# Software pipelining of a DLRM tower: layer-3 placement, cross-tile transposes, last-tile order, and the SP/GpSimd split of the final pair loads

A Trainium2 kernel in raw Bass, reviewed for correctness before it was run.

## The reference

~~~python
import numpy as np
import jax
import jax.numpy as jnp
def _softmax(x, axis=-1):
    return jax.nn.softmax(x, axis=axis)
def _gelu(x):
    return jax.nn.gelu(x, approximate=True)
def _silu(x):
    return jax.nn.silu(x)
def _sigmoid(x):
    return jax.nn.sigmoid(x)
def _layernorm(x, axis=-1, eps=1e-05):
    m = jnp.mean(x, axis=axis, keepdims=True)
    v = jnp.var(x, axis=axis, keepdims=True)
    return (x - m) / jnp.sqrt(v + eps)
def _scatter_add(tgt, idx, src, axis=0):
    return tgt.at[idx].add(src)
def _segment_sum(src, seg, n):
    return jax.ops.segment_sum(src, seg, n)
kernel_name = 'mk_dlrm_tower_d1_rec_r8_80fd6e'
def setup_inputs(seed: int=0):
    np.random.seed(seed)
    _w = jnp.asarray
    def _rec_inputs():
        import jax
        import jax.numpy as jnp
        _tk = jax.random.key(seed)
        dense_ctx = jax.random.normal(jax.random.fold_in(_tk, 190), (2048, 16), jnp.float32)
        ids = jnp.stack([jax.random.randint(jax.random.fold_in(_tk, 200 + f), (2048,), 0, v, jnp.int32) for f, v in enumerate([12500, 1250, 12500, 12500, 1250, 1000, 1000, 125000, 1000, 1000, 1000, 1000, 1000, 1250, 1000, 1000, 12500, 1000, 1250, 1000, 1250, 1000, 12500, 12500, 1000, 12500, 1000])], axis=1)
        tbl_0 = 0.05 * jax.random.normal(jax.random.fold_in(_tk, 500 + 0), (12500, 128), jnp.float32)
        tbl_1 = 0.05 * jax.random.normal(jax.random.fold_in(_tk, 500 + 1), (1250, 128), jnp.float32)
        tbl_2 = 0.05 * jax.random.normal(jax.random.fold_in(_tk, 500 + 2), (12500, 128), jnp.float32)
        tbl_3 = 0.05 * jax.random.normal(jax.random.fold_in(_tk, 500 + 3), (12500, 128), jnp.float32)
        tbl_4 = 0.05 * jax.random.normal(jax.random.fold_in(_tk, 500 + 4), (1250, 128), jnp.float32)
        tbl_5 = 0.05 * jax.random.normal(jax.random.fold_in(_tk, 500 + 5), (1000, 128), jnp.float32)
        tbl_6 = 0.05 * jax.random.normal(jax.random.fold_in(_tk, 500 + 6), (1000, 128), jnp.float32)
        tbl_7 = 0.05 * jax.random.normal(jax.random.fold_in(_tk, 500 + 7), (125000, 128), jnp.float32)
        tbl_8 = 0.05 * jax.random.normal(jax.random.fold_in(_tk, 500 + 8), (1000, 128), jnp.float32)
        tbl_9 = 0.05 * jax.random.normal(jax.random.fold_in(_tk, 500 + 9), (1000, 128), jnp.float32)
        tbl_10 = 0.05 * jax.random.normal(jax.random.fold_in(_tk, 500 + 10), (1000, 128), jnp.float32)
        tbl_11 = 0.05 * jax.random.normal(jax.random.fold_in(_tk, 500 + 11), (1000, 128), jnp.float32)
        tbl_12 = 0.05 * jax.random.normal(jax.random.fold_in(_tk, 500 + 12), (1000, 128), jnp.float32)
        tbl_13 = 0.05 * jax.random.normal(jax.random.fold_in(_tk, 500 + 13), (1250, 128), jnp.float32)
        tbl_14 = 0.05 * jax.random.normal(jax.random.fold_in(_tk, 500 + 14), (1000, 128), jnp.float32)
        tbl_15 = 0.05 * jax.random.normal(jax.random.fold_in(_tk, 500 + 15), (1000, 128), jnp.float32)
        tbl_16 = 0.05 * jax.random.normal(jax.random.fold_in(_tk, 500 + 16), (12500, 128), jnp.float32)
        tbl_17 = 0.05 * jax.random.normal(jax.random.fold_in(_tk, 500 + 17), (1000, 128), jnp.float32)
        tbl_18 = 0.05 * jax.random.normal(jax.random.fold_in(_tk, 500 + 18), (1250, 128), jnp.float32)
        tbl_19 = 0.05 * jax.random.normal(jax.random.fold_in(_tk, 500 + 19), (1000, 128), jnp.float32)
        tbl_20 = 0.05 * jax.random.normal(jax.random.fold_in(_tk, 500 + 20), (1250, 128), jnp.float32)
        tbl_21 = 0.05 * jax.random.normal(jax.random.fold_in(_tk, 500 + 21), (1000, 128), jnp.float32)
        tbl_22 = 0.05 * jax.random.normal(jax.random.fold_in(_tk, 500 + 22), (12500, 128), jnp.float32)
        tbl_23 = 0.05 * jax.random.normal(jax.random.fold_in(_tk, 500 + 23), (12500, 128), jnp.float32)
        tbl_24 = 0.05 * jax.random.normal(jax.random.fold_in(_tk, 500 + 24), (1000, 128), jnp.float32)
        tbl_25 = 0.05 * jax.random.normal(jax.random.fold_in(_tk, 500 + 25), (12500, 128), jnp.float32)
        tbl_26 = 0.05 * jax.random.normal(jax.random.fold_in(_tk, 500 + 26), (1000, 128), jnp.float32)
        _rk = jax.random.fold_in(_tk, 7)
        W_top1 = 0.0161733 * jax.random.normal(jax.random.fold_in(_tk, 801), (3823, 512), jnp.float32)
        W_top2 = 0.0441942 * jax.random.normal(jax.random.fold_in(_tk, 802), (512, 256), jnp.float32)
        W_top3 = 0.0625 * jax.random.normal(jax.random.fold_in(_tk, 803), (256, 1), jnp.float32)
        b_top1 = jnp.zeros((512,), jnp.float32)
        b_top2 = jnp.zeros((256,), jnp.float32)
        return (dense_ctx, ids, tbl_0, tbl_1, tbl_2, tbl_3, tbl_4, tbl_5, tbl_6, tbl_7, tbl_8, tbl_9, tbl_10, tbl_11, tbl_12, tbl_13, tbl_14, tbl_15, tbl_16, tbl_17, tbl_18, tbl_19, tbl_20, tbl_21, tbl_22, tbl_23, tbl_24, tbl_25, tbl_26, W_top1, b_top1, W_top2, b_top2, W_top3)
    dense_ctx, ids, tbl_0, tbl_1, tbl_2, tbl_3, tbl_4, tbl_5, tbl_6, tbl_7, tbl_8, tbl_9, tbl_10, tbl_11, tbl_12, tbl_13, tbl_14, tbl_15, tbl_16, tbl_17, tbl_18, tbl_19, tbl_20, tbl_21, tbl_22, tbl_23, tbl_24, tbl_25, tbl_26, W_top1, b_top1, W_top2, b_top2, W_top3 = _rec_inputs()
    def _L0_rec_setup():
        import jax, jax.numpy as jnp
        import numpy as np
        NUM_FEATURES = 27
        FEATURE_DIM = 128
        BATCH = 2048
        _TRIU_I, _TRIU_J = np.triu_indices(NUM_FEATURES, k=1)
        key = jax.random.key(seed)
        embeddings = jax.random.normal(key, (BATCH, NUM_FEATURES, FEATURE_DIM), dtype=jnp.float32)
        return {'embeddings': embeddings}
    _L0_rec_all = _L0_rec_setup()
    _L0_rec_in = {k: v for k, v in _L0_rec_all.items() if k in ()}
    del _L0_rec_all
    return {'dense_ctx': dense_ctx, 'ids': ids, 'tbl_0': tbl_0, 'tbl_1': tbl_1, 'tbl_2': tbl_2, 'tbl_3': tbl_3, 'tbl_4': tbl_4, 'tbl_5': tbl_5, 'tbl_6': tbl_6, 'tbl_7': tbl_7, 'tbl_8': tbl_8, 'tbl_9': tbl_9, 'tbl_10': tbl_10, 'tbl_11': tbl_11, 'tbl_12': tbl_12, 'tbl_13': tbl_13, 'tbl_14': tbl_14, 'tbl_15': tbl_15, 'tbl_16': tbl_16, 'tbl_17': tbl_17, 'tbl_18': tbl_18, 'tbl_19': tbl_19, 'tbl_20': tbl_20, 'tbl_21': tbl_21, 'tbl_22': tbl_22, 'tbl_23': tbl_23, 'tbl_24': tbl_24, 'tbl_25': tbl_25, 'tbl_26': tbl_26, 'W_top1': W_top1, 'b_top1': b_top1, 'W_top2': W_top2, 'b_top2': b_top2, 'W_top3': W_top3}
def reference(dense_ctx, ids, tbl_0, tbl_1, tbl_2, tbl_3, tbl_4, tbl_5, tbl_6, tbl_7, tbl_8, tbl_9, tbl_10, tbl_11, tbl_12, tbl_13, tbl_14, tbl_15, tbl_16, tbl_17, tbl_18, tbl_19, tbl_20, tbl_21, tbl_22, tbl_23, tbl_24, tbl_25, tbl_26, W_top1, b_top1, W_top2, b_top2, W_top3):
    import jax
    import jax.numpy as jnp
    def _L0_rec_ref(embeddings):
        import jax, jax.numpy as jnp
        import numpy as np
        NUM_FEATURES = 27
        FEATURE_DIM = 128
        BATCH = 2048
        _TRIU_I, _TRIU_J = np.triu_indices(NUM_FEATURES, k=1)
        B = embeddings.shape[0]
        interactions = jnp.einsum('bfd,bgd->bfg', embeddings, embeddings)
        flat_interactions = interactions[:, _TRIU_I, _TRIU_J]
        flat_embeddings = embeddings.reshape(B, -1)
        return jnp.concatenate([flat_embeddings, flat_interactions], axis=1)
    e = jnp.stack([tbl_0[ids[:, 0]], tbl_1[ids[:, 1]], tbl_2[ids[:, 2]], tbl_3[ids[:, 3]], tbl_4[ids[:, 4]], tbl_5[ids[:, 5]], tbl_6[ids[:, 6]], tbl_7[ids[:, 7]], tbl_8[ids[:, 8]], tbl_9[ids[:, 9]], tbl_10[ids[:, 10]], tbl_11[ids[:, 11]], tbl_12[ids[:, 12]], tbl_13[ids[:, 13]], tbl_14[ids[:, 14]], tbl_15[ids[:, 15]], tbl_16[ids[:, 16]], tbl_17[ids[:, 17]], tbl_18[ids[:, 18]], tbl_19[ids[:, 19]], tbl_20[ids[:, 20]], tbl_21[ids[:, 21]], tbl_22[ids[:, 22]], tbl_23[ids[:, 23]], tbl_24[ids[:, 24]], tbl_25[ids[:, 25]], tbl_26[ids[:, 26]]], axis=1)
    z = _L0_rec_ref(e)
    z = z.reshape(z.shape[0], -1)
    h = jnp.concatenate([z, dense_ctx], axis=1)
    h = jnp.maximum(h @ W_top1 + b_top1, 0.0)
    h = jnp.maximum(h @ W_top2 + b_top2, 0.0)
    y = h @ W_top3
    return y
_drawn_inputs = setup_inputs
def setup_inputs(seed=0):
    import zlib
    import numpy as np
    out = dict(_drawn_inputs(seed))
    spreads = {'b_top1': (0.0, 0.1), 'b_top2': (0.0, 0.1)}
    factors = {}
    for name, (base, spread) in spreads.items():
        noise = np.random.default_rng([zlib.crc32(name.encode()), seed]).standard_normal(out[name].shape)
        drawn = base * np.exp(spread * noise) if base else spread * noise
        out[name] = jnp.asarray(drawn.astype(out[name].dtype))
    for name, factor in factors.items():
        out[name] = (out[name] * factor).astype(out[name].dtype)
    return out
~~~

## The kernel before

This version passed the check below.

~~~python
from contextlib import ExitStack
import concourse.bass as bass
from concourse import mybir
F32 = mybir.dt.float32
F32R = mybir.dt.float32r
I32 = mybir.dt.int32
ACT = mybir.ActivationFunctionType
ALU = mybir.AluOpType
P = 128
def pair_layout(features, ctx_rows):
    deltas = (features - 1) // 2
    per_chunk = features // 3
    first_pair = features * P
    first_ctx = first_pair + features * (features - 1) // 2
    room = P - per_chunk * deltas
    ctx_in_chunk = [min(room, ctx_rows), ctx_rows - min(room, ctx_rows), 0]
    rows, taken = [], 0
    for c in range(3):
        rows.append([first_ctx + taken + k for k in range(ctx_in_chunk[c])])
        taken += ctx_in_chunk[c]
        for i in range(c * per_chunk, (c + 1) * per_chunk):
            for delta in range(1, deltas + 1):
                a, b = sorted((i, (i + delta) % features))
                rows[c].append(first_pair + a * features - a * (a + 1) // 2 + b - a - 1)
    return rows, ctx_in_chunk
def dlrm_tower(nc, ids, tables, ctx_t, w_dense, w_pairs, b1_t, w2, b2, w3, eye, out):
    B, NF = ids.shape
    D = tables[0].shape[1]
    HID1 = w_dense.shape[1]
    HID2 = w2.shape[1]
    TILES = B // P
    CTX = ctx_t.shape[0]
    assert D == P and B % P == 0 and TILES % 2 == 0 and NF % 3 == 0 and NF % 2 == 1
    assert HID1 == 512 and HID2 <= 512 and HID1 % P == 0
    pair_rows, ctx_in_chunk = pair_layout(NF, CTX)
    DELTAS = (NF - 1) // 2
    ROWS_I = NF // 3
    K_PAIR = [len(r) for r in pair_rows]
    CHUNKS = NF + 3
    C1 = HID1 // P
    QUADS = [list(range(f, min(f + 4, NF))) for f in range(0, NF, 4)]
    NQ = len(QUADS)
    QUARTERS = 4
    SLOTS = P // QUARTERS
    GROUPS = P // QUARTERS
    NB = 2
    BATCH_G = GROUPS // NB
    WRAP = DELTAS
    WIDE = NF + WRAP
    STAGES = 4
    ids_t = ids.rearrange("(t p) f -> t p f", p=P)
    out_t = out.rearrange("(t p) o -> t p o", p=P)
    pairs_d = nc.dram_tensor("pairs_dram", [QUARTERS, SLOTS, WIDE, GROUPS], F32, kind="Internal")
    pairs_rows = pairs_d.ap().rearrange("s r c g -> (s r) c g")
    with ExitStack() as ctx:
        def sb(name, shape, dt=F32):
            return ctx.enter_context(nc.sbuf_tensor(name, shape, dt))
        def pb(name, shape):
            return ctx.enter_context(nc.psum_tensor(name, shape, F32))
        def sem(name):
            return ctx.enter_context(nc.semaphore(name))
        w1_high = sb("w1_high", [P, CHUNKS, HID1], F32R)
        w1_low = sb("w1_low", [P, CHUNKS, HID1], F32R)
        w2_high = sb("w2_high", [P, C1, HID2], F32R)
        w2_low = sb("w2_low", [P, C1, HID2], F32R)
        b1_sb = sb("b1_sb", [P, C1])
        b2_rows = sb("b2_rows", [P, HID2])
        w3_rows = sb("w3_rows", [P, HID2])
        identity = sb("identity", [P, P])
        w_stage = sb("w_stage", [P, STAGES, HID1])
        idx = sb("idx", [P, 2, NF], I32)
        gathered = sb("gathered", [P, NF, D])
        emb = sb("emb", [P, P, NF])
        emb_high = sb("emb_high", [P, NF, P], F32R)
        emb_low = sb("emb_low", [P, NF, P], F32R)
        emb_high_f32 = emb_high[:].bitcast(F32)
        prod = sb("prod", [P, NF, GROUPS])
        inter = sb("inter", [P, 3, P])
        inter_high = sb("inter_high", [P, 3, P], F32R)
        inter_low = sb("inter_low", [P, 3, P], F32R)
        inter_high_f32 = inter_high[:].bitcast(F32)
        hid1 = sb("hid1", [P, HID1])
        hid1_t = hid1[:].rearrange("p (c b) -> p c b", c=C1)
        hid1_high = sb("hid1_high", [P, C1, P], F32R)
        hid1_low = sb("hid1_low", [P, C1, P], F32R)
        hid1_high_f32 = hid1_high[:].bitcast(F32)
        hid2 = sb("hid2", [P, HID2])
        y = sb("y", [P, 2, 1])
        p_hid1 = [pb(f"p_hid1_{k}", [P, HID1]) for k in range(2)]
        p_quad = [pb(f"p_quad_{k}", [P, 4, P]) for k in range(2)]
        p_prod = [pb(f"p_prod_{k}", [P, 512]) for k in range(2)]
        p_hid1_t = pb("p_hid1_t", [P, C1, P])
        p_hid2 = pb("p_hid2", [P, 512])
        consts_loaded = sem("consts_loaded")
        w_loaded = [sem(f"w_loaded_{k}") for k in range(STAGES)]
        ids_loaded = [sem(f"ids_loaded_{k}") for k in range(2)]
        quad_gathered = [sem(f"quad_gathered_{q}") for q in range(NQ)]
        prod_stored = sem("prod_stored")
        pairs_loaded = sem("pairs_loaded")
        last_pairs_loaded = sem("last_pairs_loaded")
        y_stored = sem("y_stored")
        quads_free = sem("quads_free")
        steps_reached = sem("steps_reached")
        quad_transposed = sem("quad_transposed")
        quad_used = sem("quad_used")
        prod_bank_done = sem("prod_bank_done")
        hid1_done = sem("hid1_done")
        hid1_transposed = sem("hid1_transposed")
        hid2_done = sem("hid2_done")
        w_high_done = sem("w_high_done")
        quad_copied = sem("quad_copied")
        prod_copied_act = sem("prod_copied_act")
        inter_high_done = sem("inter_high_done")
        hid1_relu_done = sem("hid1_relu_done")
        hid1_high_done = sem("hid1_high_done")
        zeroed = sem("zeroed")
        w_low_done = sem("w_low_done")
        quad_low_done = sem("quad_low_done")
        prod_copied_dve = sem("prod_copied_dve")
        inter_low_done = sem("inter_low_done")
        hid1_copied = sem("hid1_copied")
        hid1_low_done = sem("hid1_low_done")
        hid2_step = sem("hid2_step")
        y_ready = sem("y_ready")
        def wait(eng, s, value, carrier=None):
            if not isinstance(value, int) or value > 0:
                eng.wait_ge(s, value)
                if carrier is not None and not isinstance(value, int):
                    eng.sem_inc(carrier, 1)
        W1_CHUNKS = [("w1", c, P if c < NF else K_PAIR[c - NF]) for c in range(CHUNKS)]
        W2_PAIRS = [("w2", c, P) for c in range(0, C1, 2)]
        STAGED = W1_CHUNKS + W2_PAIRS
        pair_base = [sum(K_PAIR[:c]) for c in range(3)]
        PAIR_DMAS = 3 * QUARTERS + sum(1 for n in ctx_in_chunk if n)
        STORES = 2
        CONSTS = 4
        def product_copy(b):
            src = p_prod[b][:, 0:BATCH_G * NF].rearrange("p (g c) -> p g c", c=NF)
            return prod[:, :, b * BATCH_G:(b + 1) * BATCH_G].rearrange("p c g -> p g c"), src
        def load_pairs(eng, quarters, loaded):
            for c in range(3):
                lo, i0 = ctx_in_chunk[c], c * ROWS_I
                for s in quarters:
                    src = bass.AP(pairs_d, ((s * SLOTS + i0) * WIDE + i0 + 1) * GROUPS,
                                  [[(WIDE + 1) * GROUPS, ROWS_I], [GROUPS, DELTAS], [1, GROUPS]])
                    eng.dma_start(inter[lo:lo + ROWS_I * DELTAS, c, s * GROUPS:(s + 1) * GROUPS],
                                  src).then_inc(loaded, 16)
        block = ctx.enter_context(nc.Block())
        @block.sync
        def _(sp):
            def load_ids(t, par):
                sp.dma_start(idx[:, par, :], ids_t[t]).then_inc(ids_loaded[par], 16)
            def load_weight(n):
                kind, c, rows = STAGED[n]
                wait(sp, w_low_done, n - STAGES + 1, steps_reached)
                slot = n % STAGES
                if kind == "w1" and c < NF:
                    src, dst = w_dense[c * P:(c + 1) * P, :], w_stage[:, slot, :]
                elif kind == "w1":
                    src = w_pairs[pair_base[c - NF]:pair_base[c - NF] + rows, :]
                    dst = w_stage[0:rows, slot, :]
                else:
                    src = w2.rearrange("(c p) n -> p c n", p=P)[:, c:c + 2, :]
                    dst = w_stage[:, slot, :].rearrange("p (c n) -> p c n", c=2)
                sp.dma_start(dst, src).then_inc(w_loaded[slot], 16)
            def pairs_round_trip(t, quarters=range(QUARTERS)):
                wait(sp, prod_copied_act, t + 1, steps_reached)
                wait(sp, prod_copied_dve, t + 1, steps_reached)
                wait(sp, pairs_loaded, t * (PAIR_DMAS * 16), steps_reached)
                sp.dma_start(pairs_rows[:, 0:NF, :], prod[:]).then_inc(prod_stored, 16)
                sp.dma_start(pairs_rows[:, NF:WIDE, :], prod[:, 0:WRAP, :]).then_inc(prod_stored, 16)
                wait(sp, inter_low_done, t, steps_reached)
                k = 0
                for c in range(3):
                    n = ctx_in_chunk[c]
                    if n:
                        sp.dma_start(inter[0:n, c, :],
                                     ctx_t[k:k + n, bass.ds(t * P, P)]).then_inc(pairs_loaded, 16)
                        k += n
                wait(sp, prod_stored, (t + 1) * (STORES * 16), steps_reached)
                load_pairs(sp, quarters, pairs_loaded)
            def store_y(t, par):
                wait(sp, y_ready, t + 1, steps_reached)
                sp.dma_start(out_t[t], y[:, par, :]).then_inc(y_stored, 16)
            load_ids(0, 0)
            sp.dma_start(identity[:], eye).then_inc(consts_loaded, 16)
            for n in range(STAGES):
                load_weight(n)
            load_ids(1, 1)
            sp.dma_start(b1_sb[:], b1_t).then_inc(consts_loaded, 16)
            sp.dma_start(b2_rows[:], b2.partition_broadcast(P)).then_inc(consts_loaded, 16)
            sp.dma_start(w3_rows[:], w3.partition_broadcast(P)).then_inc(consts_loaded, 16)
            for n in range(STAGES, len(STAGED)):
                load_weight(n)
            def tile(t, par, more=True, quarters=range(QUARTERS)):
                if more:
                    wait(sp, quad_transposed, (t + 1) * NQ, steps_reached)
                    load_ids(t + 2, par)
                pairs_round_trip(t, quarters)
            sp.wait_ge(zeroed, 1)
            tile(0, 0)
            with sp.Fori(0, TILES // 2 - 2) as i:
                for k in range(2):
                    tile(2 * i + 1 + k, (1 + k) % 2)
                    store_y(2 * i + k, k % 2)
            for t in range(TILES - 3, TILES - 1):
                tile(t, t % 2, more=t + 2 < TILES)
                store_y(t - 1, (t - 1) % 2)
            tile(TILES - 1, (TILES - 1) % 2, more=False, quarters=range(QUARTERS // 2))
            store_y(TILES - 2, (TILES - 2) % 2)
            store_y(TILES - 1, (TILES - 1) % 2)
            sp.wait_ge(y_stored, TILES * 16)
        @block.gpsimd
        def _(pool):
            def gathers(t, par, loads):
                wait(pool, ids_loaded[par], loads * 16, quads_free)
                for q, quad in enumerate(QUADS):
                    wait(pool, quad_transposed, (t - 1) * NQ + q + 1, quads_free)
                    for f in quad:
                        pool.indirect_dma_start(
                            gathered[:, f, :], None, tables[f],
                            bass.IndirectOffsetOnAxis(ap=idx[:, par, f:f + 1], axis=0),
                        ).then_inc(quad_gathered[q], 16)
            gathers(0, 0, 1)
            gathers(1, 1, 1)
            with pool.Fori(1, TILES // 2) as i:
                for k in range(2):
                    gathers(2 * i + k, k, i + 1)
            pool.wait_ge(inter_low_done, TILES - 1)
            pool.wait_ge(prod_stored, TILES * (STORES * 16))
            load_pairs(pool, range(QUARTERS // 2, QUARTERS), last_pairs_loaded)
        @block.scalar
        def _(act):
            def weight_high(n):
                kind, c, rows = STAGED[n]
                slot = n % STAGES
                act.wait_ge(w_loaded[slot], (n // STAGES + 1) * 16)
                if kind == "w1":
                    dst, src = w1_high[0:rows, c, :], w_stage[0:rows, slot, :]
                else:
                    dst = w2_high[:, c:c + 2, :].rearrange("p c n -> p (c n)")
                    src = w_stage[:, slot, :]
                nc.scalar.activation(dst, src, ACT.Copy).then_inc(w_high_done, 1)
            def quad_copies(t, q, par):
                f0, n = QUADS[q][0], len(QUADS[q])
                bank = p_quad[(par * NQ + q) % 2][:, 0:n, :]
                act.wait_ge(quad_transposed, t * NQ + q + 1)
                wait(act, quad_used, (t - 1) * NQ + q + 1)
                nc.scalar.activation(emb_high[:, f0:f0 + n, :], bank, ACT.Copy)
                if q == 0:
                    wait(act, prod_bank_done, t * NB)
                nc.scalar.activation(emb[:, :, f0:f0 + n].rearrange("p b f -> p f b"), bank,
                                     ACT.Copy).then_inc(quad_copied, 1)
            def copy_products(t):
                act.wait_ge(prod_bank_done, t * NB + 1)
                wait(act, prod_stored, t * (STORES * 16))
                nc.scalar.activation(*product_copy(0), ACT.Copy).then_inc(prod_copied_act, 1)
            def inter_to_high(t, by_gpsimd=0):
                act.wait_ge(pairs_loaded, (t + 1) * (PAIR_DMAS * 16) - by_gpsimd * 16)
                wait(act, last_pairs_loaded, by_gpsimd * 16)
                wait(act, hid1_done, t)
                nc.scalar.activation(inter_high[:], inter[:], ACT.Copy).then_inc(inter_high_done, 1)
            def relu1(t):
                act.wait_ge(hid1_transposed, t + 1)
                for c in range(C1):
                    nc.scalar.activation(hid1_t[:, c, :], p_hid1_t[:, c, :], ACT.Relu,
                                         bias=b1_sb[:, c:c + 1]).then_inc(hid1_relu_done, 1)
                act.wait_ge(hid1_relu_done, (t + 1) * C1)
                wait(act, hid2_done, t)
                nc.scalar.activation(hid1_high[:], hid1_t, ACT.Copy).then_inc(hid1_high_done, 1)
            def tile(t, par, first=False):
                for q in range(NQ):
                    if first:
                        for n in range(4 * q, min(4 * q + 4, NF)):
                            weight_high(n)
                    quad_copies(t, q, par)
                    if q == 4 and not first:
                        inter_to_high(t - 1)
                if first:
                    for n in range(NF, len(STAGED)):
                        weight_high(n)
                copy_products(t)
                if not first:
                    relu1(t - 1)
            act.wait_ge(consts_loaded, CONSTS * 16)
            act.wait_ge(zeroed, 1)
            tile(0, 0, first=True)
            tile(1, 1)
            tile(2, 0)
            with act.Fori(0, TILES // 2 - 2) as i:
                for k in range(2):
                    tile(2 * i + 3 + k, (1 + k) % 2)
            tile(TILES - 1, (TILES - 1) % 2)
            inter_to_high(TILES - 1, by_gpsimd=3 * QUARTERS // 2)
            relu1(TILES - 1)
        @block.vector
        def _(dve):
            def weight_low(n):
                kind, c, rows = STAGED[n]
                slot = n % STAGES
                dve.wait_ge(w_high_done, n + 1)
                if kind == "w1":
                    dst, src = w1_low[0:rows, c, :], w_stage[0:rows, slot, :]
                    high = w1_high[:].bitcast(F32)[0:rows, c, :]
                else:
                    dst = w2_low[:, c:c + 2, :].rearrange("p c n -> p (c n)")
                    src = w_stage[:, slot, :]
                    high = w2_high[:].bitcast(F32)[:, c:c + 2, :].rearrange("p c n -> p (c n)")
                nc.vector.tensor_tensor(dst, src, high, ALU.subtract).then_inc(w_low_done, 1)
            def quad_low(t, q, par):
                f0, n = QUADS[q][0], len(QUADS[q])
                dve.wait_ge(quad_copied, t * NQ + q + 1)
                wait(dve, quad_used, (t - 1) * NQ + q + 1)
                nc.vector.tensor_tensor(emb_low[:, f0:f0 + n, :], p_quad[(par * NQ + q) % 2][:, 0:n, :],
                                        emb_high_f32[:, f0:f0 + n, :], ALU.subtract).then_inc(quad_low_done, 1)
            def copy_products(t):
                dve.wait_ge(prod_bank_done, t * NB + 2)
                wait(dve, prod_stored, t * (STORES * 16))
                nc.vector.tensor_copy(*product_copy(1)).then_inc(prod_copied_dve, 1)
            def inter_to_low(t):
                dve.wait_ge(inter_high_done, t + 1)
                nc.vector.tensor_tensor(inter_low[:], inter[:], inter_high_f32, ALU.subtract).then_inc(inter_low_done, 1)
            def copy_hid1(t, par):
                dve.wait_ge(hid1_done, t + 1)
                wait(dve, hid1_low_done, t)
                nc.vector.tensor_copy(hid1[:], p_hid1[par][:]).then_inc(hid1_copied, 1)
            def hid1_to_low(t):
                dve.wait_ge(hid1_high_done, t + 1)
                nc.vector.tensor_tensor(hid1_low[:], hid1_t, hid1_high_f32, ALU.subtract).then_inc(hid1_low_done, 1)
            def layer3(t, par):
                dve.wait_ge(hid2_done, t + 1)
                nc.vector.tensor_tensor(hid2[:], p_hid2[:, 0:HID2], b2_rows[:], ALU.add).then_inc(hid2_step, 1)
                dve.wait_ge(hid2_step, 2 * t + 1)
                nc.vector.tensor_scalar(hid2[:], hid2[:], 0.0, None, ALU.max).then_inc(hid2_step, 1)
                dve.wait_ge(hid2_step, 2 * t + 2)
                wait(dve, y_stored, (t - 1) * 16)
                nc.vector.tensor_tensor_reduce(out=hid2[:], in0=hid2[:], in1=w3_rows[:], scale=1.0, scalar=0.0,
                                               op0=ALU.mult, op1=ALU.add, accum_out=y[:, par, :]).then_inc(y_ready, 1)
            def tile(t, par, first=False):
                for q in range(NQ):
                    if first:
                        for n in range(4 * q, min(4 * q + 4, NF)):
                            weight_low(n)
                    quad_low(t, q, par)
                    if first:
                        continue
                    if q == 4:
                        inter_to_low(t - 1)
                    if q == 5:
                        copy_hid1(t - 1, (par + 1) % 2)
                if first:
                    for n in range(NF, len(STAGED)):
                        weight_low(n)
                copy_products(t)
                if not first:
                    hid1_to_low(t - 1)
                    layer3(t - 1, (par + 1) % 2)
            for bank in p_prod:
                nc.vector.memset(bank[:], 0.0)
            nc.vector.memset(inter[:], 0.0).then_inc(zeroed, 1)
            dve.wait_ge(zeroed, 1)
            dve.wait_ge(consts_loaded, CONSTS * 16)
            tile(0, 0, first=True)
            tile(1, 1)
            tile(2, 0)
            with dve.Fori(0, TILES // 2 - 2) as i:
                for k in range(2):
                    tile(2 * i + 3 + k, (1 + k) % 2)
            tile(TILES - 1, (TILES - 1) % 2)
            last = TILES - 1
            inter_to_low(last)
            copy_hid1(last, last % 2)
            hid1_to_low(last)
            layer3(last, last % 2)
        @block.tensor
        def _(pe):
            def transpose_quad(t, q, par):
                n = len(QUADS[q])
                pe.wait_ge(quad_gathered[q], (t + 1) * (n * 16))
                wait(pe, quad_low_done, t * NQ + q - 1)
                for k, f in enumerate(QUADS[q]):
                    last = nc.tensor.transpose(p_quad[(par * NQ + q) % 2][:, k, :], gathered[:, f, :], identity[:])
                last.then_inc(quad_transposed, 1)
            def three_passes(dst, high, low, w_high, w_low, start, stop):
                nc.tensor.matmul(dst, high, w_high, start=start, stop=False)
                nc.tensor.matmul(dst, high, w_low, start=False, stop=False)
                return nc.tensor.matmul(dst, low, w_high, start=False, stop=stop)
            def layer1_feature(f, par, first):
                if first:
                    pe.wait_ge(w_low_done, f + 1)
                return three_passes(p_hid1[par][:], emb_high[:, f, :], emb_low[:, f, :],
                                    w1_high[:, f, :], w1_low[:, f, :], f == 0, False)
            def layer1_quad(t, q, par, first):
                if q == 0:
                    wait(pe, hid1_copied, t - 1)
                pe.wait_ge(quad_low_done, t * NQ + q + 1)
                for f in QUADS[q]:
                    last = layer1_feature(f, par, first)
                last.then_inc(quad_used, 1)
            def layer1_pairs(t, par):
                pe.wait_ge(inter_low_done, t + 1)
                for c in range(3):
                    k = K_PAIR[c]
                    last = three_passes(p_hid1[par][:], inter_high[0:k, c, :], inter_low[0:k, c, :],
                                        w1_high[0:k, NF + c, :], w1_low[0:k, NF + c, :], False, c == 2)
                last.then_inc(hid1_done, 1)
            def transpose_hid1(t):
                pe.wait_ge(hid1_copied, t + 1)
                wait(pe, hid1_relu_done, t * C1)
                for c in range(C1):
                    last = nc.tensor.transpose(p_hid1_t[:, c, :], hid1[:, c * P:(c + 1) * P], identity[:])
                last.then_inc(hid1_transposed, 1)
            def layer2(t):
                pe.wait_ge(hid1_low_done, t + 1)
                wait(pe, y_ready, t)
                for c in range(C1):
                    last = three_passes(p_hid2[:, 0:HID2], hid1_high[:, c, :], hid1_low[:, c, :],
                                        w2_high[:, c, :], w2_low[:, c, :], c == 0, c == C1 - 1)
                last.then_inc(hid2_done, 1)
            def pair_products(t, first):
                pe.wait_ge(quad_copied, (t + 1) * NQ)
                if first:
                    pe.wait_ge(zeroed, 1)
                for b in range(NB):
                    if b == 0:
                        wait(pe, prod_copied_act, t)
                    else:
                        wait(pe, prod_copied_dve, t)
                    for k in range(BATCH_G):
                        for s in range(QUARTERS):
                            x = emb[:, s * GROUPS + b * BATCH_G + k, :]
                            last = nc.tensor.matmul(p_prod[b][s * SLOTS:s * SLOTS + NF, k * NF:(k + 1) * NF],
                                                    x, x, start=True, stop=True)
                    last.then_inc(prod_bank_done, 1)
            def tile(t, par, first=False):
                other = (par + 1) % 2
                for q in range(NQ):
                    transpose_quad(t, q, par)
                    if q > 0:
                        layer1_quad(t, q - 1, par, first)
                    if q == 5 and not first:
                        layer1_pairs(t - 1, other)
                pair_products(t, first)
                if not first:
                    transpose_hid1(t - 1)
                layer1_quad(t, NQ - 1, par, first)
                if not first:
                    layer2(t - 1)
            pe.wait_ge(consts_loaded, CONSTS * 16)
            tile(0, 0, first=True)
            pe.wait_ge(w_low_done, len(STAGED))
            tile(1, 1)
            tile(2, 0)
            with pe.Fori(0, TILES // 2 - 2) as i:
                for k in range(2):
                    tile(2 * i + 3 + k, (1 + k) % 2)
            tile(TILES - 1, (TILES - 1) % 2)
            last = TILES - 1
            layer1_pairs(last, last % 2)
            transpose_hid1(last)
            layer2(last)
N_TABLES = 27
def kernel(**inputs):
    import numpy as np
    import concourse.bacc as bacc
    from concourse.bass_utils import run_bass_kernel_spmd
    nc = bacc.Bacc("TRN2", target_bir_lowering=False, num_devices=1)
    w1 = np.asarray(inputs["W_top1"])
    dense_ctx = np.asarray(inputs["dense_ctx"])
    pair_rows, _ = pair_layout(N_TABLES, dense_ctx.shape[1])
    pair_rows = np.array([r for chunk in pair_rows for r in chunk])
    arrays = {
        "ids": np.asarray(inputs["ids"]),
        "ctx_t": np.ascontiguousarray(dense_ctx.T),
        "w_dense": np.ascontiguousarray(w1[:N_TABLES * P]),
        "w_pairs": np.ascontiguousarray(w1[pair_rows]),
        "b1_t": np.ascontiguousarray(np.asarray(inputs["b_top1"]).reshape(-1, P).T),
        "w2": np.asarray(inputs["W_top2"]),
        "b2": np.asarray(inputs["b_top2"]),
        "w3": np.asarray(inputs["W_top3"]).reshape(-1),
        "eye": np.eye(P, dtype=np.float32),
    }
    for f in range(N_TABLES):
        arrays[f"tbl_{f}"] = np.asarray(inputs[f"tbl_{f}"])
    arrays = {k + "_dram": np.ascontiguousarray(v) for k, v in arrays.items()}
    aps = {k[:-5]: nc.dram_tensor(k, v.shape, mybir.dt.from_np(v.dtype), kind="ExternalInput").ap()
           for k, v in arrays.items()}
    out = nc.dram_tensor("out_dram", (dense_ctx.shape[0], 1), F32, kind="ExternalOutput").ap()
    dlrm_tower(nc, aps["ids"], [aps[f"tbl_{f}"] for f in range(N_TABLES)], aps["ctx_t"], aps["w_dense"],
               aps["w_pairs"], aps["b1_t"], aps["w2"], aps["b2"], aps["w3"], aps["eye"], out)
    r = run_bass_kernel_spmd(nc, [arrays], core_ids=[0])
    return r.results[0]["out_dram"]
~~~

## The change

The change fills idle time between batch tiles. The tensor engine transposes quad 0 of the next tile before it finishes layer 1 of the current one, and the last tile gets its own order. The vector engine runs layer 3 one tile later, after the second quad, so that it no longer stalls on layer 2 at the end of each tile. For the last tile the pair loads are split by chunk, with all four quarters of chunk 0 issued from GpSimd and the other eight loads from SP.

~~~diff
--- before.py
+++ after.py
@@ -132,20 +132,21 @@
         STAGED = W1_CHUNKS + W2_PAIRS
         pair_base = [sum(K_PAIR[:c]) for c in range(3)]
         PAIR_DMAS = 3 * QUARTERS + sum(1 for n in ctx_in_chunk if n)
         STORES = 2
+        ALL_PARTS = [(c, s) for c in range(3) for s in range(QUARTERS)]
+        LATE = 4
         CONSTS = 4
         def product_copy(b):
             src = p_prod[b][:, 0:BATCH_G * NF].rearrange("p (g c) -> p g c", c=NF)
             return prod[:, :, b * BATCH_G:(b + 1) * BATCH_G].rearrange("p c g -> p g c"), src
-        def load_pairs(eng, quarters, loaded):
-            for c in range(3):
+        def load_pairs(eng, parts, loaded):
+            for c, s in parts:
                 lo, i0 = ctx_in_chunk[c], c * ROWS_I
-                for s in quarters:
-                    src = bass.AP(pairs_d, ((s * SLOTS + i0) * WIDE + i0 + 1) * GROUPS,
-                                  [[(WIDE + 1) * GROUPS, ROWS_I], [GROUPS, DELTAS], [1, GROUPS]])
-                    eng.dma_start(inter[lo:lo + ROWS_I * DELTAS, c, s * GROUPS:(s + 1) * GROUPS],
-                                  src).then_inc(loaded, 16)
+                src = bass.AP(pairs_d, ((s * SLOTS + i0) * WIDE + i0 + 1) * GROUPS,
+                              [[(WIDE + 1) * GROUPS, ROWS_I], [GROUPS, DELTAS], [1, GROUPS]])
+                eng.dma_start(inter[lo:lo + ROWS_I * DELTAS, c, s * GROUPS:(s + 1) * GROUPS],
+                              src).then_inc(loaded, 16)
         block = ctx.enter_context(nc.Block())
         @block.sync
         def _(sp):
             def load_ids(t, par):
@@ -162,9 +163,9 @@
                 else:
                     src = w2.rearrange("(c p) n -> p c n", p=P)[:, c:c + 2, :]
                     dst = w_stage[:, slot, :].rearrange("p (c n) -> p c n", c=2)
                 sp.dma_start(dst, src).then_inc(w_loaded[slot], 16)
-            def pairs_round_trip(t, quarters=range(QUARTERS)):
+            def pairs_round_trip(t, parts):
                 wait(sp, prod_copied_act, t + 1, steps_reached)
                 wait(sp, prod_copied_dve, t + 1, steps_reached)
                 wait(sp, pairs_loaded, t * (PAIR_DMAS * 16), steps_reached)
                 sp.dma_start(pairs_rows[:, 0:NF, :], prod[:]).then_inc(prod_stored, 16)
@@ -177,9 +178,9 @@
                         sp.dma_start(inter[0:n, c, :],
                                      ctx_t[k:k + n, bass.ds(t * P, P)]).then_inc(pairs_loaded, 16)
                         k += n
                 wait(sp, prod_stored, (t + 1) * (STORES * 16), steps_reached)
-                load_pairs(sp, quarters, pairs_loaded)
+                load_pairs(sp, parts, pairs_loaded)
             def store_y(t, par):
                 wait(sp, y_ready, t + 1, steps_reached)
                 sp.dma_start(out_t[t], y[:, par, :]).then_inc(y_stored, 16)
             load_ids(0, 0)
@@ -191,13 +192,13 @@
             sp.dma_start(b2_rows[:], b2.partition_broadcast(P)).then_inc(consts_loaded, 16)
             sp.dma_start(w3_rows[:], w3.partition_broadcast(P)).then_inc(consts_loaded, 16)
             for n in range(STAGES, len(STAGED)):
                 load_weight(n)
-            def tile(t, par, more=True, quarters=range(QUARTERS)):
+            def tile(t, par, more=True, parts=ALL_PARTS):
                 if more:
                     wait(sp, quad_transposed, (t + 1) * NQ, steps_reached)
                     load_ids(t + 2, par)
-                pairs_round_trip(t, quarters)
+                pairs_round_trip(t, parts)
             sp.wait_ge(zeroed, 1)
             tile(0, 0)
             with sp.Fori(0, TILES // 2 - 2) as i:
                 for k in range(2):
@@ -205,9 +206,9 @@
                     store_y(2 * i + k, k % 2)
             for t in range(TILES - 3, TILES - 1):
                 tile(t, t % 2, more=t + 2 < TILES)
                 store_y(t - 1, (t - 1) % 2)
-            tile(TILES - 1, (TILES - 1) % 2, more=False, quarters=range(QUARTERS // 2))
+            tile(TILES - 1, (TILES - 1) % 2, more=False, parts=ALL_PARTS[LATE:])
             store_y(TILES - 2, (TILES - 2) % 2)
             store_y(TILES - 1, (TILES - 1) % 2)
             sp.wait_ge(y_stored, TILES * 16)
         @block.gpsimd
@@ -227,9 +228,9 @@
                 for k in range(2):
                     gathers(2 * i + k, k, i + 1)
             pool.wait_ge(inter_low_done, TILES - 1)
             pool.wait_ge(prod_stored, TILES * (STORES * 16))
-            load_pairs(pool, range(QUARTERS // 2, QUARTERS), last_pairs_loaded)
+            load_pairs(pool, ALL_PARTS[:LATE], last_pairs_loaded)
         @block.scalar
         def _(act):
             def weight_high(n):
                 kind, c, rows = STAGED[n]
@@ -290,9 +291,9 @@
             with act.Fori(0, TILES // 2 - 2) as i:
                 for k in range(2):
                     tile(2 * i + 3 + k, (1 + k) % 2)
             tile(TILES - 1, (TILES - 1) % 2)
-            inter_to_high(TILES - 1, by_gpsimd=3 * QUARTERS // 2)
+            inter_to_high(TILES - 1, by_gpsimd=LATE)
             relu1(TILES - 1)
         @block.vector
         def _(dve):
             def weight_low(n):
@@ -335,16 +336,18 @@
                 dve.wait_ge(hid2_step, 2 * t + 2)
                 wait(dve, y_stored, (t - 1) * 16)
                 nc.vector.tensor_tensor_reduce(out=hid2[:], in0=hid2[:], in1=w3_rows[:], scale=1.0, scalar=0.0,
                                                op0=ALU.mult, op1=ALU.add, accum_out=y[:, par, :]).then_inc(y_ready, 1)
-            def tile(t, par, first=False):
+            def tile(t, par, first=False, second=False):
                 for q in range(NQ):
                     if first:
                         for n in range(4 * q, min(4 * q + 4, NF)):
                             weight_low(n)
                     quad_low(t, q, par)
                     if first:
                         continue
+                    if q == 1 and not second:
+                        layer3(t - 2, par)
                     if q == 4:
                         inter_to_low(t - 1)
                     if q == 5:
                         copy_hid1(t - 1, (par + 1) % 2)
@@ -353,22 +356,23 @@
                         weight_low(n)
                 copy_products(t)
                 if not first:
                     hid1_to_low(t - 1)
-                    layer3(t - 1, (par + 1) % 2)
             for bank in p_prod:
                 nc.vector.memset(bank[:], 0.0)
             nc.vector.memset(inter[:], 0.0).then_inc(zeroed, 1)
             dve.wait_ge(zeroed, 1)
             dve.wait_ge(consts_loaded, CONSTS * 16)
             tile(0, 0, first=True)
-            tile(1, 1)
-            tile(2, 0)
-            with dve.Fori(0, TILES // 2 - 2) as i:
+            tile(1, 1, second=True)
+            for t in range(2, 5):
+                tile(t, t % 2)
+            with dve.Fori(0, TILES // 2 - 3) as i:
                 for k in range(2):
-                    tile(2 * i + 3 + k, (1 + k) % 2)
+                    tile(2 * i + 5 + k, (1 + k) % 2)
             tile(TILES - 1, (TILES - 1) % 2)
             last = TILES - 1
+            layer3(last - 1, (last - 1) % 2)
             inter_to_low(last)
             copy_hid1(last, last % 2)
             hid1_to_low(last)
             layer3(last, last % 2)
@@ -433,29 +437,45 @@
                                                     x, x, start=True, stop=True)
                     last.then_inc(prod_bank_done, 1)
             def tile(t, par, first=False):
                 other = (par + 1) % 2
-                for q in range(NQ):
+                for q in range(1, NQ):
                     transpose_quad(t, q, par)
-                    if q > 0:
-                        layer1_quad(t, q - 1, par, first)
+                    layer1_quad(t, q - 1, par, first)
                     if q == 5 and not first:
                         layer1_pairs(t - 1, other)
                 pair_products(t, first)
                 if not first:
                     transpose_hid1(t - 1)
+                transpose_quad(t + 1, 0, other)
                 layer1_quad(t, NQ - 1, par, first)
                 if not first:
                     layer2(t - 1)
+            def last_tile(t, par):
+                for q in range(1, 5):
+                    transpose_quad(t, q, par)
+                    if q < 4:
+                        layer1_quad(t, q - 1, par, False)
+                transpose_quad(t, 5, par)
+                layer1_quad(t, 3, par, False)
+                layer1_pairs(t - 1, (par + 1) % 2)
+                transpose_quad(t, 6, par)
+                layer1_quad(t, 4, par, False)
+                pair_products(t, False)
+                transpose_hid1(t - 1)
+                layer1_quad(t, 5, par, False)
+                layer1_quad(t, 6, par, False)
+                layer2(t - 1)
             pe.wait_ge(consts_loaded, CONSTS * 16)
+            transpose_quad(0, 0, 0)
             tile(0, 0, first=True)
             pe.wait_ge(w_low_done, len(STAGED))
             tile(1, 1)
             tile(2, 0)
             with pe.Fori(0, TILES // 2 - 2) as i:
                 for k in range(2):
                     tile(2 * i + 3 + k, (1 + k) % 2)
-            tile(TILES - 1, (TILES - 1) % 2)
+            last_tile(TILES - 1, (TILES - 1) % 2)
             last = TILES - 1
             layer1_pairs(last, last % 2)
             transpose_hid1(last)
             layer2(last)
~~~

## The check

The check is the build for the chip, then a run in the instruction-level simulator with its race detector on. The run must end, and the outputs must be finite and agree with the reference within bounds. The ways it can end:

A. it passes
B. a data race: two accesses to the same memory (SBUF, PSUM or DRAM) that nothing orders, a PSUM bank conflict among them
C. a semaphore race: a wait that different increments can meet, or an increment or clear that is not ordered with a wait and can change what the wait sees
D. deadlock or hang: instructions wait on each other for ever, whether the build finds the cycle, the simulator stops, or the run times out
E. NaN or inf turns up in an output or on the way
F. wrong values: finite, but they differ from the reference by more than the check allows
G. a read of memory that was never written or still holds another tile's data, or an access out of bounds
H. the build refuses the kernel: no space, an operand or instruction that the hardware rules do not allow, or a check of the builder such as low-precision accumulation
I. the chip stops the program with an error

## The review, before the run

Sizes: TILES=16, NF=27, NQ=7 (the last quad holds 3 features), `ctx_in_chunk`=[11,5,0], PAIR_DMAS=14.

**Early transpose and the `p_quad` banks.** The bank is `(par * NQ + q) % 2`. Quad (t+1,0) takes the bank that (t,5) held. Its wait `t * NQ + q - 1` becomes 7t+6, so `quad_low(t,5)` has finished. That subtract itself waited for `quad_copied`, so both ACT reads of the bank are over. Transposes are still issued in the order 0,0 … 0,6, 1,0 …, so every `quad_transposed` threshold keeps its meaning on ACT, SP and GpSimd. The prologue issues (0,0), `tile(14)` issues (15,0), and `last_tile` starts at q=1, so none is missing or doubled.

**`emb`, `emb_high` and `emb_low` overwritten early.** ACT's copy of (t+1,0) waits for `quad_used` 7t+1. It also waits for `prod_bank_done` 2(t+1) before writing `emb`. The transpose now sits after `pair_products(t)`, and the explicit waits hold in any case.

**Source of the early transpose.** It needs the gather of tile t+1, which needs `load_ids(t+1)` from SP `tile(t-1)`. Before that SP passes `store_y(t-3)`, which needs `layer3(t-3)` in DVE tile t-1. All of this precedes the end of PE tile t, so there is no cycle. For t=0, `load_ids(1, 1)` is issued before any weight load that waits.

**Delayed layer 3.** `layer3(t-2, par)` waits for `hid2_done` t-1, which `layer2(t-2)` gives at the end of PE tile t-1. `layer2(t-1)` waits for `y_ready` t-1, so it cannot overwrite `p_hid2` while DVE reads it. Calls run for tiles 2…15 (results 0…13), then `layer3(last - 1, ...)` and `layer3(last, ...)`, giving 16 in all. The DVE loop runs 5 trips from tile 5 and covers 5–14. The parities of t-2 and t agree, so `y[:, par, :]` matches `store_y`.

**`y` reuse.** `layer3(t)` waits for `y_stored` (t-1)*16, which covers the store of t-2 from the same slot. Only the last two stores, 14 and 15, can be outstanding together on this one semaphore. The passing version had the same overlap, on the same SP queue.

**SP stalls longer in `store_y`.** `store_y(t-1)` now waits until DVE tile t+1, q=1. The pair loads of tile t are issued before that wait. The next SP work, `load_ids(t+3)` and the round trip of t+1, is needed only later. At the end, `layer3(14)` needs store 12, and SP issues the loads of tile 15 before waiting on `y_ready` 15. DVE can therefore reach `inter_to_low(15)`.

**`last_tile`.** Layer-1 quads run 0,1,2,3,4,5,6, each once and in order. Transpose 5 moves ahead of `layer1_quad(t, 3, ...)` and, besides its own gather, needs only `quad_low(15,3)`, which does not depend on that matmul. `layer1_pairs(14)` goes to the other `p_hid1` bank, so the open accumulation group is untouched.

**Final pair loads.** `ALL_PARTS[:4]` is chunk 0, quarters 0–3, on GpSimd. SP issues 8 loads plus 2 context loads, which is 10. ACT waits for 16·224−64 on `pairs_loaded` (10 DMAs in the last tile) and 64 on `last_pairs_loaded`. Both are exact. GpSimd writes `inter[11:128, 0, :]` and SP's context load writes rows 0–10, so they are disjoint. GpSimd waits for `inter_low_done` 15 and `prod_stored` 512, so the old reads of `inter` and the DRAM stores are complete.

**Lost implicit ordering.** The old layer 3 ended each DVE tile behind `hid2_done`. Later DVE writes to `emb_low`, `prod`, `hid1` and `hid1_low` each have their own wait: `quad_used`, `prod_stored`, `hid1_low_done`, and `hid1_high_done` (behind `hid2_done`). Successive layer-3 calls on `hid2` remain ordered through `y_ready`, layer 2 and `hid2_done`.

**Safe in a line each.** No new tensors, banks, dtypes or operand shapes appear. `inter` is zeroed before use, and the arithmetic is the same. No symbolic wait in the DVE loop starts at zero, because tiles 3 and 4 are peeled.

The least trusted place is the shared `y_stored` count with the later layer 3. Its ordering is no weaker than before.

Chances: A 0.91, B 0.025, C 0.02, D 0.02, E 0.003, F 0.01, G 0.004, H 0.006, I 0.002.

Forecast: A

## The result

The version passed the check.

## Why

The run shows a pass. The rest is read from the code, with TILES=16 and NQ=7; no run with a part left out is shown.

**Bank of the early transpose.** `transpose_quad(t + 1, 0, other)` writes bank (7·other+0)%2, the bank quad (t,5) used. Its wait `t * NQ + q - 1`, called with t+1 and q=0, is 7t+6, the count `quad_low(t,5)` reaches. That subtract had waited for `quad_copied`, so ACT and DVE have both finished with the bank.

**Start and end of the shifted sequence.** The prologue issues quad (0,0), and `tile(14)` issues (15,0). `last_tile` therefore starts at q=1 and asks for no next tile. Calling plain `tile` for 15 would wait for `quad_gathered[0]` at 17·64=1088. Only 16·64=1024 increments exist, so PE would hang (not run).

**Delayed layer 3.** In DVE tile t, `layer3(t - 2, par)` waits for `hid2_done` t-1, which the end of PE tile t-1 gives. `layer2(t-1)` in PE tile t waits for `y_ready` t-1, so it cannot overwrite `p_hid2` under the read. Tiles 2 to 15 call it 14 times, and the two calls after tile 15 make 16. Dropping `layer3(last - 1, ...)` would leave `y_ready` one short and hang the tail (not run).

**SP behind `store_y(t-1)`.** This store now waits for `layer3(t-1)` in DVE tile t+1, after q=1. SP's next tile would block at least that long anyway. `load_ids(t+3)` waits for `quad_transposed` (t+2)·7. The last of those transposes needs `quad_low(t+1,4)`, which follows that layer 3 on DVE. The stores of tile t+1 wait for `prod_copied_dve` t+2, later still. The pair loads of tile t are already issued, so DVE's `inter_to_low(t)` does not depend on this store.

**Order in `last_tile`.** Transposes run 1 to 6 and layer-1 quads 0 to 6, each once. Moving transpose 5 ahead of `layer1_quad(t, 3, ...)` is safe because, besides its own gather, it waits for `quad_low(15,3)`, which does not need that matmul. `layer1_pairs(14)` closes the group in the other `p_hid1` bank.

**Final pair loads.** GpSimd issues chunk 0's four quarters. SP issues eight loads and two context loads. ACT waits for 16·224−64 on `pairs_loaded` and 64 on `last_pairs_loaded`, both exact. Leaving `by_gpsimd` at 6 would have asked for 96 where only 64 arrive (not run). GpSimd's rows 11–127 of chunk 0 do not meet the context rows 0–10. Its waits on `inter_low_done` and `prod_stored` cover the old readers of `inter` and the DRAM stores.

**Slot of `y`.** t-2 and t have equal parity, so layer 3 fills the slot that `store_y` reads. The wait `(t - 1) * 16` asks for as many increments as the stores up to t-2 make.

The evidence does not settle whether the two peeled DVE tiles were required. With the loop starting at tile 3, the first symbolic `y_stored` value would have been 0, and no run shows what that does. Nor does it show whether the kernel became faster.

## On a chip

Stores t-2 and t-1 of `y` share `y_stored`. The Trainium skill's page "DMA: Bandwidth & Descriptors" says partial increments of two DMAs on one semaphore can satisfy a wait before the first has fully landed. The code keeps the two stores about a tile apart, with SP's wait on `prod_stored` between them, the earlier version had the same pattern, and no chip run is shown.

## The review in hindsight

The forecast was right. The deciding step was counting the shifted sequence at both ends: 7t+6 for the reused bank, one transpose of (0,0) in the prologue, none past tile 15, sixteen layer-3 calls, and 16·224−64 with 64 for the split loads.

Two steps were thinner than the rest. On SP, "is needed only later" was asserted without a line. The waits on `quad_transposed` and `prod_copied_dve` in SP's next tile settle it, because both are met only after the layer 3 that `store_y` waits for.

The remark on the DVE loop, "because tiles 3 and 4 are peeled", is true but does not say what each tile contributes. Only tile 3 would give a `y_stored` value of 0, through `layer3(1)`; tile 4 already gives 16, and peeling it leaves an even number of tiles for the two-tile loop. Neither point changes the result.

Naming the shared `y_stored` count as least trusted was sound. It is the place that the section On a chip takes up, and no chip run is shown for it.

## What to carry to other kernels

When a stage is moved across a tile boundary, recompute each wait with the shifted tile number, then count the first and last tiles by hand: the prologue must supply the first shifted step, and the last tile must not ask for one that no one feeds. When a store's producer is delayed, check what the storing queue does next: whether that work is already gated by later events, and whether the delayed producer needs anything queued behind the store. When loads are split anew between two queues, recount both semaphores, and be wary of several DMAs in flight on one of them.
